# A change to a kernel

A Trainium2 kernel in raw Bass. Each change is traced through the code before it is run; then its result is given, and at the end why.

## The inputs

From the reference program:

~~~python
kernel_name = 'mk_sandwich_d2_jaxref_r8_e1bb50'
~~~

The reference program's inputs, by name, type and shape:

~~~text
L0_attn_data: float32 [2, 1024, 128]
L0_attn_W_qkv: float32 [128, 3072]
L0_attn_b_qkv: float32 [3072]
L0_attn_W_out: float32 [1024, 128]
L0_attn_b_out: float32 [128]
L0_ffn_enc_W: float32 [128, 256]
L0_ffn_enc_b: float32 [256]
L0_ffn_s2c_W: float32 [256, 64]
L0_ffn_s2c_b: float32 [64]
L0_ffn_rW1: float32 [64, 64]
L0_ffn_rb1: float32 [64]
L0_ffn_rW2: float32 [64, 8]
L0_ffn_rb2: float32 [8]
L0_ffn_We1: float32 [8, 64, 128]
L0_ffn_be1: float32 [8, 128]
L0_ffn_We2: float32 [8, 128, 64]
L0_ffn_be2: float32 [8, 64]
L0_ffn_c2s_W: float32 [64, 256]
L0_ffn_c2s_b: float32 [256]
L0_ffn_dec_W: float32 [256, 128]
L0_ffn_dec_b: float32 [128]
L0_ffn_ln_g: float32 [128]
L0_ffn_ln_b: float32 [128]
L1_attn_w_qkv: float32 [384, 128]
L1_attn_b_qkv: float32 [384]
L1_attn_w_o: float32 [128, 128]
L1_attn_b_o: float32 [128]
L1_ffn_Wr: float32 [128, 8]
L1_ffn_W1: float32 [8, 128, 512]
L1_ffn_b1: float32 [8, 512]
L1_ffn_W2: float32 [8, 512, 128]
L1_ffn_b2: float32 [8, 128]
~~~

## The kernel

This version passes the check below. Parts that the changes do not touch are left out, as marked.

~~~python
from contextlib import ExitStack
import concourse.bass as bass
from concourse import mybir
F32 = mybir.dt.float32
F32R = mybir.dt.float32r
BF16 = mybir.dt.bfloat16
ALU = mybir.AluOpType
ACT = mybir.ActivationFunctionType
X = mybir.AxisListType.X
P = 128
EPS = 1e-5
BANK = 512
TILES = BANK // P
# ... lines 14 to 22 left out
class Buffers:
    pass
# ... lines 25 to 27 left out
class Chain:
    def __init__(self, eng, sem, before=0):
        self.eng, self.sem, self.before, self.n = eng, sem, before, 0
    def link(self, ins):
        ins.then_inc(self.sem, 1)
        self.n += 1
        self.eng.wait_ge(self.sem, self.before + self.n)
def embed(nc, m, s):
    with ExitStack() as ctx:
# ... lines 37 to 40 left out
        turned = [ctx.enter_context(nc.psum_tensor(f"em_turned{c}", [P, BANK], F32)) for c in range(4)]
# ... lines 42 to 59 left out
        def _(dve):
# ... lines 61 to 77 left out
            for c in range(4):
                dve.wait_ge(s["em_hi"], c + 1)
                cols = slice(c * BANK, (c + 1) * BANK)
# ... lines 81 to 83 left out
        def _(act):
            act.wait_ge(s["eps_ready"], 1)
            for c in range(4):
                act.wait_ge(s["em_var"], c + 1)
                nc.scalar.activation(rstd[:, c, :], mv[:, c, :, 1], ACT.Sqrt,
                                     bias=m.eps[:, 0:1]).then_inc(s["em_sqrt"], 1)
            for c in range(4):
                act.wait_ge(s["em_turned"], c + 1)
                cols = slice(c * BANK, (c + 1) * BANK)
# ... lines 93 to 102 left out
def attention(nc, m, s):
    with ExitStack() as ctx:
        def sb(name, shape, dt=F32):
            return ctx.enter_context(nc.sbuf_tensor(name, shape, dt))
# ... lines 107 to 132 left out
        HALF = [slice(0, HD), slice(HD, P)]
# ... lines 134 to 165 left out
        def _(sp):
            def load_pair(p):
                cols = bass.ts(p, P)
                sp.dma_start(w_raw[:, :, :], W[:, 0:2, cols]).then_inc(s["pair_loaded"], 16)
                sp.dma_start(w_v[:, :], W[:, 2, cols]).then_inc(s["pair_loaded"], 16)
                sp.dma_start(b_qk[:, :], B[cols, 0:2]).then_inc(s["pair_loaded"], 16)
                sp.dma_start(b_v[:, :], m.inputs["b_qkv"][bass.ds(p * P + 2 * HEADS * HD, P)].partition_broadcast(P)
                             ).then_inc(s["pair_loaded"], 16)
            def next_pair(p, first=False):
                u = uses_in(p, 0, first=first)
                sp.wait_ge(s["shared_free"][u.bank("v", 1)], u.earlier("v", 1) + 1)
                load_pair(p + 1)
            def out_weights(p, first=False):
                if not first:
                    u = uses_in(p, 0)
                    sp.wait_ge(s["shared_free"][u.bank("proj", 1)], u.earlier("proj", 1) + 1)
                sp.dma_start(w_out[:, :], m.inputs["W_out"][bass.ts(p, P), :]).then_inc(s["w_out_loaded"], 16)
            def invert(p, n, u):
                st = p * 2 + n
                for c in range(2):
                    sp.wait_ge(s["shared_free"][u.bank("sum", c)], u.earlier("sum", c) + 1)
                for h in range(2):
                    sp.dma_start(sum_cols[:, h, :], row_sum[h * HD:h * HD + 1, :].rearrange("o (p j) -> o p j", j=8)
                                 ).then_inc(s["sum_cols_ready"], 16)
                sp.wait_ge(s["inverted"], st + 1)
                sp.dma_start(inv_dram[n].rearrange("h (p j) -> p h j", j=8), inv_cols[:, :, :]
                             ).then_inc(s["inv_stored"], 16)
                sp.wait_ge(s["inv_stored"], st * 16 + 16)
                wait(sp, s["normalised"], st)
# ... lines 195 to 197 left out
            def copy_leading(p, n):
                st = p * 2 + n
                for j, (what, to) in enumerate(((q_both, q_shift), (k_hi, k_hi))):
                    sp.wait_ge(s["leading_ready"], st * 4 + 2 * j + 2)
                    for h in range(2):
                        sp.dma_start(to[n][h][(HALF, OTHER)[j][h], :].bitcast(F32), what[n][h][HALF[h], :].bitcast(F32)
# ... lines 204 to 212 left out
                    out_weights(p)
            load_pair(0)
            out_weights(0, first=True)
# ... lines 216 to 221 stand in the diff
            step(PAIRS - 1, 0)
            step(PAIRS - 1, 1, last=True)
            invert(PAIRS - 1, 1, epilogue)
        @block.tensor
        def _(pe):
# ... lines 227 to 231 left out
            def project_qk(u, what, c, p, n):
                j = "qk".index(what)
                pe.wait_ge(s["w_split"], p + 1)
                out = take(u, what, c)
                cols = slice(n * 1024 + c * BANK, n * 1024 + (c + 1) * BANK)
                nc.tensor.matmul(out[:, :], w_hi[:, j, :], m.xT_hi[:, cols], start=True, stop=False)
# ... lines 238 to 240 left out
            def project_v(u, j, n):
                out = take(u, "v", j)
                for t in range(TILES):
                    tok = n * 1024 + (j * TILES + t) * P
# ... lines 245 to 280 left out
            def weigh(p, n, kt, between):
                for h in range(2):
                    pe.wait_ge(s["exp_done"][h], (p * 2 + n) * 8 + kt + 1)
                if kt == 0:
                    wait(pe, s["raw_out_ready"], p * 2 + n)
                for c in range(2):
# ... lines 287 to 289 left out
                    if c == 1:
                        last.then_inc(s["weighed"], 1)
# ... lines 292 to 302 left out
            def project_out(u, p, n):
                pe.wait_ge(s["w_out_loaded"], p * 16 + 16)
                pe.wait_ge(s["normalised"], p * 2 + n + 1)
# ... lines 306 to 339 left out
            pe.wait_ge(s["filled"], 1)
# ... lines 341 to 362 left out
        def _(act):
# ... lines 364 to 366 left out
            def leading(u, what, c, n):
                j = "qk".index(what)
                ps = got(u, what, c)
                for h in range(2):
                    to = (q_both if what == "q" else k_hi)[n][h]
                    last = nc.scalar.activation(to[HALF[h], C[c]], ps[HALF[h], :], ACT.Identity,
                                                bias=b_qk[HALF[h], j:j + 1])
# ... lines 374 to 431 left out
        def _(dve):
# ... lines 433 to 448 left out
            def values(u, n):
                bias = b_v[:, :].unsqueeze(1).broadcast_to([P, TILES, P])
# ... lines 451 to 484 left out
                nc.vector.tensor_copy(w_hi[:, :, :], w_raw[:, :, :]).then_inc(s["w_hi_ready"], 1)
# ... lines 486 to 530 left out
        def _(pool):
# ... lines 532 to 542 left out
            last.then_inc(s["filled"], 1)
            def step(p, n, first=False):
                st = p * 2 + n
                for kt in range(1, 8):
                    for h in range(2):
                        pool.wait_ge(s["exp_done"][h], st * 8 + kt + 1)
                        if kt == 1:
                            if not (first or (isinstance(p, int) and p == 0)):
                                pool.wait_ge(s["normalised"], st - 1)
# ... lines 552 to 590 left out
EXPERTS = 8
GATE_LINKS = 14
def pick_two(nc, ch, t, logits, bias, rank, weights_wanted, weights_ready, value):
    dve = ch.eng
    shape = [P, t.tiles, EXPERTS]
    def wide(a):
        return a[:, :].unsqueeze(2).broadcast_to(shape)
    ranks = rank[:, :].unsqueeze(1).broadcast_to(shape)
    if bias is None:
        ch.link(nc.vector.tensor_copy(t.logit[:, :, :], logits))
    else:
        ch.link(nc.vector.tensor_tensor(t.logit[:, :, :], logits, bias[:, :].unsqueeze(1).broadcast_to(shape), ALU.add))
    def choose(values, best, chosen):
        ch.link(nc.vector.tensor_reduce(best[:, :], values, X, ALU.max))
        ch.link(nc.vector.tensor_tensor(t.score[:, :, :], values, wide(best), ALU.is_equal))
        ch.link(nc.vector.tensor_tensor(t.score[:, :, :], t.score[:, :, :], ranks, ALU.mult))
        ch.link(nc.vector.tensor_reduce(t.first[:, :], t.score[:, :, :], X, ALU.max))
        ch.link(nc.vector.tensor_tensor(chosen[:, :, :], t.score[:, :, :], wide(t.first), ALU.is_equal))
    choose(t.logit[:, :, :], t.best1, t.chosen1)
    ch.link(nc.vector.scalar_tensor_tensor(out=t.rest[:, :, :], in0=t.chosen1[:, :, :], scalar=LEAST,
                                           in1=t.logit[:, :, :], op0=ALU.mult, op1=ALU.add))
    choose(t.rest[:, :, :], t.best2, t.chosen2)
    nc.vector.tensor_tensor(t.gap[:, :], t.best1[:, :], t.best2[:, :], ALU.subtract).then_inc(weights_wanted, 1)
    dve.wait_ge(weights_ready, value)
    ch.link(nc.vector.tensor_tensor(t.chosen1[:, :, :], t.chosen1[:, :, :], wide(t.weight1), ALU.mult))
    ch.link(nc.vector.tensor_tensor(t.chosen2[:, :, :], t.chosen2[:, :, :], wide(t.weight2), ALU.mult))
    return nc.vector.tensor_tensor(t.gates[:, :, :], t.chosen1[:, :, :], t.chosen2[:, :, :], ALU.add)
# ... lines 618 to 623 left out
def gating_buffers(sb, name, tiles):
    g = Buffers()
    g.tiles = tiles
    g.logit, g.score, g.rest, g.chosen1, g.chosen2, g.gates = (
        sb(f"{name}_{what}", [P, tiles, EXPERTS]) for what in ("logit", "score", "rest", "chosen1", "chosen2", "gates"))
    g.best1, g.best2, g.first, g.gap, g.weight1, g.weight2 = (
        sb(f"{name}_{what}", [P, tiles]) for what in ("best1", "best2", "first", "gap", "weight1", "weight2"))
    return g
M0, H0 = 64, 256
# ... lines 633 to 659 stand in the diff
        xT_hi, xT_lo = sb("xT_hi_pair", [P, PAIR], F32R), sb("xT_lo_pair", [P, PAIR], F32R)
        spikes = sb("spikes", [P, 2, PAIR])
        cont = sb("cont", [P, PAIR], F32R)
        router = sb("router", [M0, PAIR])
        mixed = sb("mixed0", [P, 2 * TILES, M0])
        gates_T = sb("gates_T", [EXPERTS, PAIR])
        moe = sb("moe", [M0, PAIR])
# ... lines 667 to 670 left out
        hidden = [sb(f"hidden0_{c}", [P, BANK]) for c in range(2)]
        part = [sb(f"part0_{c}", [P, TILES, M0]) for c in range(2)]
        def pb(name, shape):
            return ctx.enter_context(nc.psum_tensor(name, shape, F32))
        turned = [pb(f"turned0_{c}", [P, BANK]) for c in range(2)]
        narrow = [pb(f"narrow0_{c}", [P, BANK]) for c in range(2)]
        hid = [pb(f"hid0_{c}", [P, BANK]) for c in range(2)]
        eout = [pb(f"eout0_{c}", [P, BANK]) for c in range(2)]
        wide = [hid, eout]
        turned_t = [a[:, :].rearrange("p (t d) -> p t d", t=TILES) for a in turned]
        eout_t = [a[:, 0:TILES * M0].rearrange("p (t d) -> p t d", t=TILES) for a in eout]
        logits = turned[0][:, 0:2 * TILES * EXPERTS].rearrange("p (t e) -> p t e", t=2 * TILES)
# ... lines 683 to 732 stand in the diff
                    e, c = k // 2, k % 2
                    if e >= 1:
                        pe.wait_ge(s["f0_hidden"], i * STEPS + (k - 1))
                    nc.tensor.matmul(hid[c][:, :], e1_hi[:, e, :], cont[:, COLS[c]], start=True, stop=False)
                    nc.tensor.matmul(hid[c][:, :], e1_lo[:, e, :], cont[:, COLS[c]], start=False, stop=True
                                     ).then_inc(s["f0_hidden_sum"], 1)
                def expert_out(k):
                    e, c = k // 2, k % 2
                    pe.wait_ge(s["f0_hidden"], i * STEPS + (k + 1))
# ... lines 742 to 748 stand in the diff
                    pe.wait_ge(s["f0_yT"], i * 2 + (c + 1))
                    for t in range(TILES):
                        last = nc.tensor.transpose(turned_t[c][:, t, :], yT[:, c * BANK + t * P:c * BANK + (t + 1) * P],
                                                   m.ident[:, :])
                    last.then_inc(s["f0_y_turned"], 1)
                for c in range(2):
                    pe.wait_ge(s["f0_xn"], i * 2 + (c + 1))
                    for t in range(TILES):
                        last = nc.tensor.transpose(turned_t[c][:, t, :], xn[:, c * TILES + t, :], m.ident[:, :])
# ... lines 758 to 773 stand in the diff
                    pe.wait_ge(s["f0_cont_lo"], i * 2 + (c + 1))
                    nc.tensor.matmul(narrow[c][0:M0, :], r1_hi[:, :], cont[:, COLS[c]], start=True, stop=False)
                    nc.tensor.matmul(narrow[c][0:M0, :], r1_lo[:, :], cont[:, COLS[c]], start=False, stop=True
                                     ).then_inc(s["f0_router"], 1)
                    expert_hidden(c)
                for c in range(2):
# ... lines 780 to 786 stand in the diff
                    expert_out(k)
                    if k + 2 < STEPS:
                        expert_hidden(k + 2)
                    if k in (6, 7):
                        if k == 6:
                            pe.wait_ge(s["f0_gates"], i + 1)
                        c = k - 6
                        for t in range(TILES):
                            last = nc.tensor.transpose(turned[c][0:EXPERTS, t * P:(t + 1) * P],
                                                       g.gates[:, c * TILES + t, :], m.ident[:, :])
                        last.then_inc(s["f0_gates_turned"], 1)
# ... lines 798 to 804 stand in the diff
                    for t in range(TILES):
                        last = nc.tensor.matmul(narrow[c][0:M0, t * P:(t + 1) * P], mixed[:, c * TILES + t, :],
                                                m.ident[:, :], start=False, stop=t == TILES - 1,
                                                skip_group_check=True)
                    last.then_inc(s["f0_moe_sum"], 1)
# ... lines 810 to 823 stand in the diff
                    pe.wait_ge(s["f0_xn2"], i * 2 + (c + 1))
                    for t in range(TILES):
                        last = nc.tensor.transpose(turned_t[c][:, t, :], xn[:, c * TILES + t, :], m.ident[:, :])
                    last.then_inc(s["f0_x2_turned"], 1)
                for c in range(2):
                    pe.wait_ge(s["f0_xT2"], i * 2 + (c + 1))
                    nc.tensor.matmul(narrow[c][:, :], qkv_T[:, 0, :], xT2[:, COLS[c]], start=True, stop=True
                                     ).then_inc(s["f0_q"], 1)
                    for t in range(TILES):
                        tok = c * BANK + t * P
                        last = nc.tensor.matmul(wide[c][t // 2][:, (t % 2) * 256:(t % 2) * 256 + 256],
                                                xT2[:, tok:tok + P],
                                                qkv_T[:, 1:3, :].rearrange("p c d -> p (c d)"), start=True, stop=True)
                        if t % 2:
                            last.then_inc(s["f0_kv"], 1)
        @block.scalar
        def _(act):
# ... lines 841 to 846 stand in the diff
                    nc.scalar.copy(yT[:, COLS[c]], m.yT[:, bass.ds(i * PAIR + c * BANK, BANK)]).then_inc(s["f0_yT"], 1)
                norms.root(act)
                norms.root(act)
                for c in range(2):
                    act.wait_ge(s["f0_x_turned"], i * 2 + (c + 1))
                    nc.scalar.copy(xT_hi[:, COLS[c]], turned[c][:, :]).then_inc(s["f0_xT_hi"], 1)
                for c in range(2):
# ... lines 854 to 874 stand in the diff
                    if k in (8, 9):
                        c = k - 8
                        act.wait_ge(s["f0_gates_turned"], i * 2 + (c + 1))
                        nc.scalar.copy(gates_T[:, COLS[c]], turned[c][0:EXPERTS, :]).then_inc(s["f0_gates_T"], 1)
                for c in range(2):
                    act.wait_ge(s["f0_moe_sum"], i * 2 + (c + 1))
                    nc.scalar.copy(moe[:, COLS[c]], narrow[c][0:M0, :]).then_inc(s["f0_moe"], 1)
                for c in range(2):
# ... lines 883 to 889 stand in the diff
                                         ).then_inc(s["f0_decoded"], 1)
                norms.root(act)
                norms.root(act)
                norms.root(act)
                for c in range(2):
                    act.wait_ge(s["f0_x2_turned"], i * 2 + (c + 1))
                    nc.scalar.copy(xT2[:, COLS[c]], turned[c][:, :]).then_inc(s["f0_xT2"], 1)
# ... lines 897 to 917 stand in the diff
                x = m.x[:, bass.ts(i, 2 * TILES), :]
                x_tiles = [m.x[:, bass.ds(i * (2 * TILES) + t, 1), :].rearrange("p a d -> p (a d)")
                           for t in range(2 * TILES)]
                def over_rows(row):
                    return row[:, :].unsqueeze(1).broadcast_to([P, 2 * TILES, P])
                dve.wait_ge(s["f0_y_turned"], i * 2 + 2)
                ch.link(norms.norm([tile for c in range(2) for tile in tiles_of(turned_t[c])], post)[-1])
                ch.link(nc.vector.tensor_tensor(x, x, post[:, :, :], ALU.add))
                for last in norms.norm(x_tiles, xn):
                    last.then_inc(s["f0_xn"], 1)
                for c in range(2):
                    dve.wait_ge(s["f0_x_turned"], i * 2 + (c + 1))
                    dve.wait_ge(s["f0_xT_hi"], i * 2 + (c + 1))
                    nc.vector.tensor_tensor(xT_lo[:, COLS[c]], turned[c][:, :], xT_hi[:, COLS[c]].bitcast(F32),
                                            ALU.subtract).then_inc(s["f0_xT_lo"], 1)
# ... lines 933 to 942 stand in the diff
                    gate = g.gates[:, ROWS[c], e:e + 1].broadcast_to([P, TILES, M0])
                    dve.wait_ge(s["f0_eout"], i * STEPS + (k + 1))
                    to = part[c][:, :, :] if e else mixed[:, ROWS[c], :]
                    nc.vector.tensor_tensor(to, eout_t[c], gate, ALU.mult).then_inc(s["f0_part"], 1)
                    if e:
                        dve.wait_ge(s["f0_part"], i * STEPS + (k + 1))
                        ins = nc.vector.tensor_tensor(mixed[:, ROWS[c], :], mixed[:, ROWS[c], :], part[c][:, :, :],
                                                      ALU.add)
                        if e < EXPERTS - 1:
                            ch.link(ins)
                        else:
                            ins.then_inc(s["f0_mixed"], 1)
# ... lines 955 to 966 stand in the diff
                    last.then_inc(s["f0_xn2"], 1)
                assert ch.n == LINKS0, (ch.n, LINKS0)
                for c in range(2):
                    for j in range(2):
# ... lines 971 to 977 stand in the diff
HEADS1 = 8
def linear_attention(nc, m, s):
    with ExitStack() as ctx:
        w_raw = ctx.enter_context(nc.sbuf_tensor("wo_raw", [P, P], F32))
        w_ordered = ctx.enter_context(nc.sbuf_tensor("wo_ordered", [P, P], F32))
        w_T = ctx.enter_context(nc.sbuf_tensor("wo_T", [P, P], F32))
        same_head = ctx.enter_context(nc.sbuf_tensor("same_head", [P, HEADS1], F32))
        vk = ctx.enter_context(nc.sbuf_tensor("vk", [P, 2, P], F32))
        turned = ctx.enter_context(nc.psum_tensor("wo_turned", [P, P], F32))
        vk_sum = [ctx.enter_context(nc.psum_tensor(f"vk_sum{b}", [P, P], F32)) for b in range(2)]
        mix = [ctx.enter_context(nc.psum_tensor(f"mix{b}", [P, P], F32)) for b in range(2)]
        block = ctx.enter_context(nc.Block())
        @block.sync
        def _(sp):
            sp.dma_start(w_raw[:, :], m.inputs["w_o1"]).then_inc(s["wo_loaded"], 16)
        @block.tensor
        def _(pe):
            for b in range(2):
                for t in range(8):
                    kv = m.kv[:, b * 8 + t, :]
                    last = nc.tensor.matmul(vk_sum[b][:, :], kv[:, P:2 * P], kv[:, 0:P], start=t == 0, stop=t == 7)
                last.then_inc(s["vk_summed"], 1)
            pe.wait_ge(s["wo_ordered"], 1)
            nc.tensor.transpose(turned[:, :], w_ordered[:, :], m.ident[:, :]).then_inc(s["wo_turned"], 1)
            pe.wait_ge(s["wo_ready"], 1)
            for b in range(2):
                pe.wait_ge(s["vk_masked"], b + 1)
                nc.tensor.matmul(mix[b][:, :], vk[:, b, :], w_T[:, :], start=True, stop=True).then_inc(s["mixed1"], 1)
        @block.scalar
        def _(act):
            act.wait_ge(s["wo_turned"], 1)
            nc.scalar.copy(w_T[:, :], turned[:, :]).then_inc(s["wo_ready"], 1)
        @block.vector
        def _(dve):
            dve.wait_ge(s["wo_loaded"], 16)
            nc.vector.tensor_copy(w_ordered[:, :].rearrange("p (d h) -> p d h", h=HEADS1),
                                  w_raw[:, :].rearrange("p (h d) -> p d h", h=HEADS1)).then_inc(s["wo_ordered"], 1)
            nc.vector.tensor_reduce(same_head[:, :], m.ident[:, :].rearrange("p (d h) -> p h d", h=HEADS1), X, ALU.add
                                    ).then_inc(s["same_head"], 1)
            dve.wait_ge(s["same_head"], 1)
            for b in range(2):
                dve.wait_ge(s["vk_summed"], b + 1)
                nc.vector.tensor_tensor(vk[:, b, :].rearrange("p (d h) -> p d h", h=HEADS1),
                                        vk_sum[b][:, :].rearrange("p (d h) -> p d h", h=HEADS1),
                                        same_head[:, :].unsqueeze(1).broadcast_to([P, DH1, HEADS1]), ALU.mult
                                        ).then_inc(s["vk_masked"], 1)
# ... lines 1024 to 1029 left out
HC = H1 // P
# ... lines 1031 to 1034 left out
def ffn1(nc, m, s):
    with ExitStack() as ctx:
        def sb(name, shape, dt=F32):
            return ctx.enter_context(nc.sbuf_tensor(name, shape, dt))
# ... lines 1039 to 1044 left out
        post = sb("post1", [P, TILES, P])
        xn = sb("xn1", [P, TILES, P])
        xT = sb("xT1", [P, BANK])
        hidden = [sb(f"hidden1_{b}", [P, BANK]) for b in range(HC)]
# ... lines 1049 to 1052 left out
        gates_T = sb("gates_T1", [EXPERTS, BANK])
        stats, mv, rstd = sb("stats1", [P, TILES, 6]), sb("mv1", [P, TILES, 2]), sb("rstd1", [P, TILES])
        g = gating_buffers(sb, "g1", TILES)
        def pb(name, shape):
            return ctx.enter_context(nc.psum_tensor(name, shape, F32))
        turned = pb("turned1", [P, BANK])
        small = pb("small1", [P, BANK])
        hid = [pb(f"hid1_{b}", [P, BANK]) for b in range(4)]
        eout = [pb(f"eout1_{b}", [P, BANK]) for b in range(2)]
        turned_t = turned[:, :].rearrange("p (t d) -> p t d", t=TILES)
        eout_t = [e[:, :].rearrange("p (t d) -> p t d", t=TILES) for e in eout]
        logits = small[:, 0:TILES * EXPERTS].rearrange("p (t e) -> p t e", t=TILES)
# ... lines 1065 to 1070 left out
        def _(sp):
            sp.dma_start(b1[:, :, :], m.inputs["b1"].rearrange("e (c p) -> p e c", p=P)).then_inc(s["f1_loaded"], 16)
            with sp.Fori(0, CHUNKS) as i:
                sp.wait_ge(s["f1_x_out"], i + 1)
                sp.dma_start(m.out_tiles[:, bass.ts(i, TILES), :], m.x[:, bass.ts(i, TILES), :]).then_inc(s["stored"], 16)
            sp.wait_ge(s["stored"], 16 * CHUNKS)
        @block.gpsimd
        def _(pool):
            for dst, src in ((bo[:, :], m.inputs["b_o1"].partition_broadcast(P)), (wr[:, :], m.inputs["Wr"]), (b2[:, :], m.inputs["b2"])):
                pool.dma_start(dst, src).then_inc(s["f1_small_loaded"], 16)
            for e in range(EXPERTS):
                pool.wait_ge(s["w1_hi_ready"], e + 1)
                nc.gpsimd.tensor_tensor(w1_lo[:, e, :], m.w1_raw[:, e, :], w1_hi[:, e, :].bitcast(F32), ALU.subtract
                                        ).then_inc(s["w1_split"], 1)
            pool.wait_ge(s["f1_small_loaded"], 48)
        @block.tensor
        def _(pe):
            def attended(i):
                pe.wait_ge(s["f1_qT"], i + 1)
# ... lines 1090 to 1093 left out
                last.then_inc(s["f1_attended"], 1)
            def turn_x(i):
                pe.wait_ge(s["f1_xn"], i + 1)
# ... lines 1097 to 1109 left out
            def bias(i):
# ... lines 1111 to 1115 left out
            def expert_hidden(i, k):
# ... lines 1117 to 1119 left out
                cols = slice(c * P, (c + 1) * P)
# ... lines 1121 to 1165 left out
        def _(act):
# ... lines 1167 to 1179 left out
            def experts(i, first=False, last=False):
                norms = norms_of(NORMS1 if first else i * (NORMS1 + 1) + (NORMS1 - 1))
                for k in range(STEPS):
                    e, c = k // HC, k % HC
                    act.wait_ge(s["f1_hidden_sum"], i * STEPS + (k + 1))
                    if k >= HC or not first:
                        act.wait_ge(s["f1_eout"], i * STEPS + (k - HC + 1))
                    nc.scalar.activation(hidden[c][:, :], hid[c][:, :], ACT.Gelu, bias=b1[:, e, c:c + 1]
                                         ).then_inc(s["f1_hidden"], 1)
# ... lines 1189 to 1203 left out
            for e in range(EXPERTS):
                act.wait_ge(s["w1_loaded"], 32 * EXPERTS)
                nc.scalar.copy(w1_hi[:, e, :], m.w1_raw[:, e, :]).then_inc(s["w1_hi_ready"], 1)
# ... lines 1207 to 1211 left out
            act.wait_ge(s["f1_loaded"], 16)
# ... lines 1213 to 1218 left out
        def _(dve):
# ... lines 1220 to 1225 left out
            def add_attention(i, ch, norms):
                dve.wait_ge(s["f1_attended"], i + 1)
# ... lines 1228 to 1231 left out
            def normalise(i, norms):
                norms.norm(x_tiles(i), xn)[-1].then_inc(s["f1_xn"], 1)
            def split_x(i):
                dve.wait_ge(s["f1_x_turned"], i + 1)
                dve.wait_ge(s["f1_xT_hi"], i + 1)
                nc.vector.tensor_tensor(chunk_cols(m.xT_lo, i), turned[:, :], chunk_cols(m.xT_hi, i).bitcast(F32),
                                        ALU.subtract).then_inc(s["f1_xT_lo"], 1)
            def find_gates(i, ch):
                dve.wait_ge(s["f1_logits"], i + 1)
                pick_two(nc, ch, g, logits, None, m.rank, s["f1_gap"], s["f1_weights"], i + 1).then_inc(s["f1_gates"], 1)
                assert ch.n == FRONT_LINKS, (ch.n, FRONT_LINKS)
            def tail(i, before):
# ... lines 1244 to 1246 left out
                nc.vector.tensor_tensor(x_of(i), x_of(i), final[:, :, :], ALU.add).then_inc(s["f1_x_out"], 1)
                assert ch.n == TAIL_LINKS, (ch.n, TAIL_LINKS)
            def experts(i, first=False, last=False):
# ... lines 1250 to 1254 left out
                dve.wait_ge(s["f1_gates"], i + 1)
# ... lines 1256 to 1258 left out
                for e in range(EXPERTS):
                    gate = gates[:, :, e:e + 1].broadcast_to([P, TILES, P])
                    dve.wait_ge(s["f1_eout"], i * STEPS + (e + 1) * HC)
                    nc.vector.tensor_tensor(part[:, :, :], eout_t[e % 2], gate, ALU.mult).then_inc(s["f1_part"], 1)
                    dve.wait_ge(s["f1_part"], i * EXPERTS + (e + 1))
                    if e == 0:
                        dve.wait_ge(s["f1_bias"], i + 1)
                        nc.vector.tensor_tensor(mixed[:, :, :], turned_t, part[:, :, :], ALU.add
                                                ).then_inc(s["f1_biased"], 1)
                        dve.wait_ge(s["f1_biased"], i + 1)
# ... lines 1269 to 1281 left out
            dve.wait_ge(s["f1_small_loaded"], 48)
# ... lines 1283 to 1299 left out
SHORT = ["data", "W_qkv", "b_qkv", "W_out", "b_out_row", "enc_W", "enc_b", "s2c_W", "s2c_b", "rW1", "rb1", "rW2", "rb2",
         "We1", "be1", "We2", "be2", "c2s_W", "c2s_b", "dec_W", "dec_b", "ln_g", "ln_b",
         "w_qkv1", "b_qkv1", "w_o1", "b_o1", "Wr", "W1", "b1", "W2", "b2"]
SEMAPHORES = """
bias_loaded cleared em_dve em_hi em_lo em_sqrt em_turned em_var em_xn eps_ready f0_cont f0_cont_hi f0_cont_lo
# ... lines 1305 to 1317 stand in the diff
    m = Buffers()
    m.inputs = inputs
    m.out_tiles = out.rearrange("n (t p) d -> p (n t) d", p=P)
    with ExitStack() as ctx:
        def sb(name, shape, dt=F32):
            return ctx.enter_context(nc.sbuf_tensor(name, shape, dt))
# ... lines 1324 to 1326 left out
            s[name] = [ctx.enter_context(nc.semaphore(f"{name}{i}")) for i in range(count)]
        m.x = sb("x", [P, 16, P])
        m.xT = sb("xT", [P, 2048])
# ... lines 1330 to 1343 stand in the diff
        linear_attention(nc, m, s)
        ffn1(nc, m, s)
def kernel(**inputs):
# ... lines 1347 to 1351 left out
    for name, short in zip(INPUTS, SHORT):
        a = _np.ascontiguousarray(inputs[name])
# ... lines 1354 to 1359 left out
~~~

## The check

Each version is built for the chip and then run in the instruction-level simulator with its race detector on. The run must end, and the outputs must be finite and agree with the reference within bounds. A version can fail by a data race, a semaphore race, a deadlock, NaN or inf, wrong values, a read of memory that it has not written, or a refusal by the build. The simulator fills memory that was never written with NaN and refuses most reads of bytes that still belong to an earlier tile.

## Change 1, to the kernel above

~~~diff
--- before.py
+++ after.py
@@ -216,6 +216,7 @@
             copy_leading(0, 0)
             step(0, 0, first=True)
             step(0, 1)
+            load_ffn0_weights(sp, m, s)
             with sp.Fori(1, PAIRS - 1) as p:
                 step(p, 0)
                 step(p, 1)
@@ -633,27 +634,55 @@
 PAIR = 2 * BANK
 NORMS0 = 5
 LINKS0 = NORMS0 * 2 + GATE_LINKS + 2 * (EXPERTS - 1) + 5
+def ffn0_weights(nc, m, sb):
+    w = m.ffn0 = Buffers()
+    w.enc_raw, w.s2c = sb("enc_raw", [P, H0]), sb("s2c", [P, 2, M0])
+    w.r1_raw, w.e1_raw = sb("r1_raw", [P, M0]), sb("e1_raw", [P, EXPERTS, P])
+    w.r2, w.e2, w.e2_bias = sb("r2", [M0, EXPERTS]), sb("e2", [P, EXPERTS, M0]), sb("e2_bias", [EXPERTS, M0])
+    w.c2s, w.dec = sb("c2s", [M0, H0]), sb("dec", [P, 2, P])
+    w.enc_b, w.c2s_b = sb("enc_b", [P, 2]), sb("c2s_b", [P, 2])
+    w.s2c_b, w.r1_b = sb("s2c_b", [M0, 1]), sb("r1_b", [M0, 1])
+    w.e1_b, w.r2_b = sb("e1_b", [P, EXPERTS]), sb("r2_b", [P, EXPERTS])
+    w.dec_b, w.ln_g, w.ln_b = sb("dec_b", [P, P]), sb("ln_g", [P, P]), sb("ln_b", [P, P])
+    w.qkv_raw = sb("qkv_raw", [P, 3, P])
+    w.q_b, w.kv_b = sb("q_b", [P, 1]), sb("kv_b", [P, 2 * P])
+FFN0_LOADS = 23
+def load_ffn0_weights(sp, m, s):
+    w = m.ffn0
+    def load(dst, src):
+        sp.dma_start(dst, src).then_inc(s["f0_loaded"], 16)
+    load(w.enc_raw[:, :], m.inputs["enc_W"])
+    load(w.s2c[:, :, :], m.inputs["s2c_W"].rearrange("(c p) n -> p c n", p=P))
+    for half in range(2):
+        rows = slice(half * M0, (half + 1) * M0)
+        load(w.r1_raw[rows, :], m.inputs["rW1"])
+        load(w.e1_raw[rows, :, :], m.inputs["We1"].rearrange("e m h -> m e h"))
+    load(w.r2[:, :], m.inputs["rW2"])
+    load(w.e2[:, :, :], m.inputs["We2"].rearrange("e h m -> h e m"))
+    load(w.e2_bias[:, :], m.inputs["be2"])
+    load(w.c2s[:, :], m.inputs["c2s_W"])
+    load(w.dec[:, :, :], m.inputs["dec_W"].rearrange("(c p) n -> p c n", p=P))
+    load(w.qkv_raw[:, :, :], m.inputs["w_qkv1"].rearrange("(c p) d -> p c d", p=P))
+    load(w.enc_b[:, :], m.inputs["enc_b"].rearrange("(c p) -> p c", p=P))
+    load(w.c2s_b[:, :], m.inputs["c2s_b"].rearrange("(c p) -> p c", p=P))
+    load(w.s2c_b[:, :], m.inputs["s2c_b"].unsqueeze(1))
+    load(w.r1_b[:, :], m.inputs["rb1"].unsqueeze(1))
+    load(w.e1_b[:, :], m.inputs["be1"].rearrange("e p -> p e"))
+    load(w.r2_b[:, :], m.inputs["rb2"].partition_broadcast(P))
+    load(w.dec_b[:, :], m.inputs["dec_b"].partition_broadcast(P))
+    load(w.ln_g[:, :], m.inputs["ln_g"].partition_broadcast(P))
+    load(w.ln_b[:, :], m.inputs["ln_b"].partition_broadcast(P))
+    load(w.q_b[:, :], m.inputs["b_qkv1"][0:P].unsqueeze(1))
+    load(w.kv_b[:, :], m.inputs["b_qkv1"][P:3 * P].partition_broadcast(P))
 def ffn0(nc, m, s):
     with ExitStack() as ctx:
         def sb(name, shape, dt=F32):
             return ctx.enter_context(nc.sbuf_tensor(name, shape, dt))
-        enc_raw, enc_hi, enc_lo = sb("enc_raw", [P, H0]), sb("enc_hi", [P, H0], F32R), sb("enc_lo", [P, H0], F32R)
-        s2c = sb("s2c", [P, 2, M0])
-        r1_raw, r1_hi, r1_lo = sb("r1_raw", [P, M0]), sb("r1_hi", [P, M0], F32R), sb("r1_lo", [P, M0], F32R)
-        e1_raw = sb("e1_raw", [P, EXPERTS, P])
+        w = m.ffn0
+        enc_hi, enc_lo = sb("enc_hi", [P, H0], F32R), sb("enc_lo", [P, H0], F32R)
+        r1_hi, r1_lo = sb("r1_hi", [P, M0], F32R), sb("r1_lo", [P, M0], F32R)
         e1_hi, e1_lo = sb("e1_hi", [P, EXPERTS, P], F32R), sb("e1_lo", [P, EXPERTS, P], F32R)
-        r2 = sb("r2", [M0, EXPERTS])
-        e2 = sb("e2", [P, EXPERTS, M0])
-        e2_bias = sb("e2_bias", [EXPERTS, M0])
-        c2s = sb("c2s", [M0, H0])
-        dec = sb("dec", [P, 2, P])
-        enc_b, c2s_b = sb("enc_b", [P, 2]), sb("c2s_b", [P, 2])
-        s2c_b, r1_b = sb("s2c_b", [M0, 1]), sb("r1_b", [M0, 1])
-        e1_b = sb("e1_b", [P, EXPERTS])
-        r2_b = sb("r2_b", [P, EXPERTS])
-        dec_b, ln_g, ln_b = sb("dec_b", [P, P]), sb("ln_g", [P, P]), sb("ln_b", [P, P])
-        qkv_raw, qkv_T = sb("qkv_raw", [P, 3, P]), sb("qkv_T", [P, 3, P])
-        q_b, kv_b = sb("q_b", [P, 1]), sb("kv_b", [P, 2 * P])
+        qkv_T = sb("qkv_T", [P, 3, P])
         yT = sb("yT_pair", [P, PAIR])
         post = sb("post", [P, 2 * TILES, P])
         xn = sb("xn", [P, 2 * TILES, P])
@@ -683,50 +712,30 @@
         COLS = [slice(0, BANK), slice(BANK, PAIR)]
         ROWS = [slice(0, TILES), slice(TILES, 2 * TILES)]
         STEPS = 2 * EXPERTS
-        LOADS = 23
         block = ctx.enter_context(nc.Block())
         @block.sync
         def _(sp):
-            def load(dst, src):
-                sp.dma_start(dst, src).then_inc(s["f0_loaded"], 16)
-            load(enc_raw[:, :], m.inputs["enc_W"])
-            load(s2c[:, :, :], m.inputs["s2c_W"].rearrange("(c p) n -> p c n", p=P))
-            for half in range(2):
-                rows = slice(half * M0, (half + 1) * M0)
-                load(r1_raw[rows, :], m.inputs["rW1"])
-                load(e1_raw[rows, :, :], m.inputs["We1"].rearrange("e m h -> m e h"))
-            load(r2[:, :], m.inputs["rW2"])
-            load(e2[:, :, :], m.inputs["We2"].rearrange("e h m -> h e m"))
-            load(e2_bias[:, :], m.inputs["be2"])
-            load(c2s[:, :], m.inputs["c2s_W"])
-            load(dec[:, :, :], m.inputs["dec_W"].rearrange("(c p) n -> p c n", p=P))
-            load(qkv_raw[:, :, :], m.inputs["w_qkv1"].rearrange("(c p) d -> p c d", p=P))
-            load(enc_b[:, :], m.inputs["enc_b"].rearrange("(c p) -> p c", p=P))
-            load(c2s_b[:, :], m.inputs["c2s_b"].rearrange("(c p) -> p c", p=P))
-            load(s2c_b[:, :], m.inputs["s2c_b"].unsqueeze(1))
-            load(r1_b[:, :], m.inputs["rb1"].unsqueeze(1))
-            load(e1_b[:, :], m.inputs["be1"].rearrange("e p -> p e"))
-            load(r2_b[:, :], m.inputs["rb2"].partition_broadcast(P))
-            load(dec_b[:, :], m.inputs["dec_b"].partition_broadcast(P))
-            load(ln_g[:, :], m.inputs["ln_g"].partition_broadcast(P))
-            load(ln_b[:, :], m.inputs["ln_b"].partition_broadcast(P))
-            load(q_b[:, :], m.inputs["b_qkv1"][0:P].unsqueeze(1))
-            load(kv_b[:, :], m.inputs["b_qkv1"][P:3 * P].partition_broadcast(P))
             for e in range(EXPERTS):
                 sp.dma_start(m.w1_raw[:, e, :], m.inputs["W1"][e]).then_inc(s["w1_loaded"], 16)
                 sp.dma_start(m.w2[:, e, :, :], m.inputs["W2"][e].rearrange("(c p) d -> p c d", p=P)).then_inc(s["w1_loaded"], 16)
         @block.gpsimd
         def _(pool):
             nc.gpsimd.memset(e1_lo[M0:P, :, :].bitcast(F32), 0.0)
-            nc.gpsimd.memset(r1_lo[M0:P, :].bitcast(F32), 0.0).then_inc(s["f0_zeros"], 1)
+            nc.gpsimd.memset(r1_lo[M0:P, :].bitcast(F32), 0.0).then_inc(s["f0_split"], 1)
+            pool.wait_ge(s["f0_split"], 1)
+            pool.wait_ge(s["f0_w_hi"], 1)
+            for n, (lo, raw, hi) in enumerate(((enc_lo[:, :], w.enc_raw[:, :], enc_hi[:, :]),
+                                               (r1_lo[0:M0, :], w.r1_raw[0:M0, :], r1_hi[0:M0, :]),
+                                               (e1_lo[0:M0, :, :], w.e1_raw[0:M0, :, :], e1_hi[0:M0, :, :]))):
+                nc.gpsimd.tensor_tensor(lo, raw, hi.bitcast(F32), ALU.subtract).then_inc(s["f0_split"], 1)
+                if n < 2:
+                    pool.wait_ge(s["f0_split"], n + 2)
         @block.tensor
         def _(pe):
-            pe.wait_ge(s["f0_loaded"], 16 * LOADS)
+            pe.wait_ge(s["f0_loaded"], 16 * FFN0_LOADS)
             for c in range(3):
-                last = nc.tensor.transpose(turned[0][:, c * P:(c + 1) * P], qkv_raw[:, c, :], m.ident[:, :])
+                last = nc.tensor.transpose(turned[0][:, c * P:(c + 1) * P], w.qkv_raw[:, c, :], m.ident[:, :])
             last.then_inc(s["qkv_turned"], 1)
-            pe.wait_ge(s["f0_zeros"], 1)
-            pe.wait_ge(s["f0_split"], 1)
             pe.wait_ge(s["qkv_T_ready"], 1)
             with pe.Fori(0, 2) as i:
                 def expert_hidden(k):
@@ -742,7 +751,7 @@
                     if e >= 1:
                         pe.wait_ge(s["f0_part"], i * STEPS + (k - 1))
                     for t in range(TILES):
-                        last = nc.tensor.matmul(eout_t[c][:, t, :], hidden[c][:, t * P:(t + 1) * P], e2[:, e, :],
+                        last = nc.tensor.matmul(eout_t[c][:, t, :], hidden[c][:, t * P:(t + 1) * P], w.e2[:, e, :],
                                                 start=True, stop=True)
                     last.then_inc(s["f0_eout"], 1)
                 for c in range(2):
@@ -758,16 +767,17 @@
                     last.then_inc(s["f0_x_turned"], 1)
                 for c in range(2):
                     pe.wait_ge(s["f0_xT_lo"], i * 2 + (c + 1))
+                    pe.wait_ge(s["f0_split"], 4)
                     for j in range(2):
-                        w, out = slice(j * P, (j + 1) * P), wide[c][j][:, :]
-                        nc.tensor.matmul(out, enc_hi[:, w], xT_hi[:, COLS[c]], start=True, stop=False)
-                        nc.tensor.matmul(out, enc_hi[:, w], xT_lo[:, COLS[c]], start=False, stop=False)
-                        nc.tensor.matmul(out, enc_lo[:, w], xT_hi[:, COLS[c]], start=False, stop=True
+                        cols, out = slice(j * P, (j + 1) * P), wide[c][j][:, :]
+                        nc.tensor.matmul(out, enc_hi[:, cols], xT_hi[:, COLS[c]], start=True, stop=False)
+                        nc.tensor.matmul(out, enc_hi[:, cols], xT_lo[:, COLS[c]], start=False, stop=False)
+                        nc.tensor.matmul(out, enc_lo[:, cols], xT_hi[:, COLS[c]], start=False, stop=True
                                          ).then_inc(s["f0_enc"], 1)
                 for c in range(2):
                     for j in range(2):
                         pe.wait_ge(s["f0_spikes"], i * 4 + (2 * c + j + 1))
-                        last = nc.tensor.matmul(narrow[c][0:M0, :], s2c[:, j, :], spikes[:, j, COLS[c]],
+                        last = nc.tensor.matmul(narrow[c][0:M0, :], w.s2c[:, j, :], spikes[:, j, COLS[c]],
                                                 start=j == 0, stop=j == 1)
                     last.then_inc(s["f0_cont"], 1)
                 for c in range(2):
@@ -780,7 +790,7 @@
                     pe.wait_ge(s["f0_tanh"], i * 2 + (c + 1))
                     for t in range(TILES):
                         j = c * TILES + t
-                        last = nc.tensor.matmul(logits[:, j, :], router[:, j * P:(j + 1) * P], r2[:, :],
+                        last = nc.tensor.matmul(logits[:, j, :], router[:, j * P:(j + 1) * P], w.r2[:, :],
                                                 start=True, stop=True)
                 last.then_inc(s["f0_logits"], 1)
                 for k in range(STEPS):
@@ -798,7 +808,7 @@
                     if k in (10, 11):
                         c = k - 10
                         pe.wait_ge(s["f0_gates_T"], i * 2 + (c + 1))
-                        nc.tensor.matmul(narrow[c][0:M0, :], e2_bias[:, :], gates_T[:, COLS[c]], start=True,
+                        nc.tensor.matmul(narrow[c][0:M0, :], w.e2_bias[:, :], gates_T[:, COLS[c]], start=True,
                                          stop=False, skip_group_check=True)
                 for c in range(2):
                     pe.wait_ge(s["f0_mixed"], i * 2 + (c + 1))
@@ -810,14 +820,14 @@
                 for c in range(2):
                     pe.wait_ge(s["f0_moe"], i * 2 + (c + 1))
                     for j in range(2):
-                        nc.tensor.matmul(wide[c][j][:, :], c2s[:, j * P:(j + 1) * P], moe[:, COLS[c]],
+                        nc.tensor.matmul(wide[c][j][:, :], w.c2s[:, j * P:(j + 1) * P], moe[:, COLS[c]],
                                          start=True, stop=True).then_inc(s["f0_enc2"], 1)
                 for c in range(2):
                     pe.wait_ge(s["f0_spikes2"], i * 4 + (2 * c + 2))
                     for t in range(TILES):
                         tok = c * BANK + t * P
                         for j in range(2):
-                            last = nc.tensor.matmul(turned_t[c][:, t, :], spikes[:, j, tok:tok + P], dec[:, j, :],
+                            last = nc.tensor.matmul(turned_t[c][:, t, :], spikes[:, j, tok:tok + P], w.dec[:, j, :],
                                                     start=j == 0, stop=j == 1)
                     last.then_inc(s["f0_dec"], 1)
                 for c in range(2):
@@ -841,6 +851,9 @@
             act.wait_ge(s["qkv_turned"], 1)
             nc.scalar.copy(qkv_T[:, :, :], turned[0][:, 0:3 * P].rearrange("p (c d) -> p c d", c=3)
                            ).then_inc(s["qkv_T_ready"], 1)
+            nc.scalar.copy(enc_hi[:, :], w.enc_raw[:, :])
+            nc.scalar.copy(r1_hi[:, :], w.r1_raw[:, :])
+            nc.scalar.copy(e1_hi[:, :, :], w.e1_raw[:, :, :]).then_inc(s["f0_w_hi"], 1)
             with act.Fori(0, 2) as i:
                 norms = Norms(nc, None, m.carrier, s["f0_var"], s["f0_root"], m.eps, stats, mv, rstd, i * NORMS0)
                 for c in range(2):
@@ -854,21 +867,21 @@
                     for j in range(2):
                         act.wait_ge(s["f0_enc"], i * 4 + (2 * c + j + 1))
                         nc.scalar.activation(spikes[:, j, COLS[c]], wide[c][j][:, :], ACT.Sigmoid,
-                                             bias=enc_b[:, j:j + 1]).then_inc(s["f0_spikes"], 1)
+                                             bias=w.enc_b[:, j:j + 1]).then_inc(s["f0_spikes"], 1)
                 for c in range(2):
                     act.wait_ge(s["f0_cont"], i * 2 + (c + 1))
-                    nc.scalar.activation(cont[0:M0, COLS[c]], narrow[c][0:M0, :], ACT.Identity, bias=s2c_b[:, 0:1]
+                    nc.scalar.activation(cont[0:M0, COLS[c]], narrow[c][0:M0, :], ACT.Identity, bias=w.s2c_b[:, 0:1]
                                          ).then_inc(s["f0_cont_hi"], 1)
                 for c in range(2):
                     act.wait_ge(s["f0_router"], i * 2 + (c + 1))
-                    nc.scalar.activation(router[:, COLS[c]], narrow[c][0:M0, :], ACT.Tanh, bias=r1_b[:, 0:1]
+                    nc.scalar.activation(router[:, COLS[c]], narrow[c][0:M0, :], ACT.Tanh, bias=w.r1_b[:, 0:1]
                                          ).then_inc(s["f0_tanh"], 1)
                 for k in range(STEPS):
                     e, c = k // 2, k % 2
                     act.wait_ge(s["f0_hidden_sum"], i * STEPS + (k + 1))
                     if e >= 1:
                         act.wait_ge(s["f0_eout"], i * STEPS + (k - 1))
-                    nc.scalar.activation(hidden[c][:, :], hid[c][:, :], ACT.Relu, bias=e1_b[:, e:e + 1]
+                    nc.scalar.activation(hidden[c][:, :], hid[c][:, :], ACT.Relu, bias=w.e1_b[:, e:e + 1]
                                          ).then_inc(s["f0_hidden"], 1)
                     if k == 1:
                         weigh_two(nc, act, g, s["f0_gap"], s["f0_weights"], i + 1)
@@ -883,7 +896,7 @@
                     for j in range(2):
                         act.wait_ge(s["f0_enc2"], i * 4 + (2 * c + j + 1))
                         nc.scalar.activation(spikes[:, j, COLS[c]], wide[c][j][:, :], ACT.Sigmoid,
-                                             bias=c2s_b[:, j:j + 1]).then_inc(s["f0_spikes2"], 1)
+                                             bias=w.c2s_b[:, j:j + 1]).then_inc(s["f0_spikes2"], 1)
                 for c in range(2):
                     act.wait_ge(s["f0_dec_sum"], i * 2 + (c + 1))
                     nc.scalar.activation(decoded[:, ROWS[c], :], decoded[:, ROWS[c], :], ACT.Sigmoid
@@ -897,21 +910,14 @@
                 for c in range(2):
                     act.wait_ge(s["f0_q"], i * 2 + (c + 1))
                     nc.scalar.activation(m.qT[:, bass.ds(i * PAIR + c * BANK, BANK)], narrow[c][:, :], ACT.Identity,
-                                         bias=q_b[:, 0:1]).then_inc(s["f0_qT"], 1)
+                                         bias=w.q_b[:, 0:1]).then_inc(s["f0_qT"], 1)
         @block.vector
         def _(dve):
-            dve.wait_ge(s["f0_loaded"], 16 * LOADS)
-            nc.vector.tensor_copy(enc_hi[:, :], enc_raw[:, :])
-            nc.vector.tensor_copy(r1_hi[:, :], r1_raw[:, :])
-            nc.vector.tensor_copy(e1_hi[:, :, :], e1_raw[:, :, :]).then_inc(s["f0_w_hi"], 1)
             for e in range(EXPERTS):
-                nc.vector.memset(m.rank[:, e:e + 1], float(EXPERTS - e))
-            dve.wait_ge(s["f0_w_hi"], 1)
-            nc.vector.tensor_tensor(enc_lo[:, :], enc_raw[:, :], enc_hi[:, :].bitcast(F32), ALU.subtract)
-            nc.vector.tensor_tensor(r1_lo[0:M0, :], r1_raw[0:M0, :], r1_hi[0:M0, :].bitcast(F32), ALU.subtract)
-            nc.vector.tensor_tensor(e1_lo[0:M0, :, :], e1_raw[0:M0, :, :], e1_hi[0:M0, :, :].bitcast(F32), ALU.subtract
-                                    ).then_inc(s["f0_split"], 1)
-            dve.wait_ge(s["f0_split"], 1)
+                last = nc.vector.memset(m.rank[:, e:e + 1], float(EXPERTS - e))
+            last.then_inc(s["rank_ready"], 1)
+            dve.wait_ge(s["rank_ready"], 1)
+            dve.wait_ge(s["f0_loaded"], 16 * FFN0_LOADS)
             with dve.Fori(0, 2) as i:
                 ch = Chain(dve, s["f0_dve"], i * LINKS0)
                 norms = Norms(nc, ch, m.carrier, s["f0_var"], s["f0_root"], m.eps, stats, mv, rstd, i * NORMS0)
@@ -933,10 +939,10 @@
                 for c in range(2):
                     dve.wait_ge(s["f0_cont_hi"], i * 2 + (c + 1))
                     nc.vector.scalar_tensor_tensor(out=cont[M0:P, COLS[c]], in0=narrow[c][0:M0, :],
-                                                   scalar=s2c_b[:, 0:1], in1=cont[0:M0, COLS[c]].bitcast(F32),
+                                                   scalar=w.s2c_b[:, 0:1], in1=cont[0:M0, COLS[c]].bitcast(F32),
                                                    op0=ALU.add, op1=ALU.subtract).then_inc(s["f0_cont_lo"], 1)
                 dve.wait_ge(s["f0_logits"], i + 1)
-                pick_two(nc, ch, g, logits, r2_b, m.rank, s["f0_gap"], s["f0_weights"], i + 1).then_inc(s["f0_gates"], 1)
+                pick_two(nc, ch, g, logits, w.r2_b, m.rank, s["f0_gap"], s["f0_weights"], i + 1).then_inc(s["f0_gates"], 1)
                 dve.wait_ge(s["f0_gates"], i + 1)
                 for k in range(STEPS):
                     e, c = k // 2, k % 2
@@ -955,12 +961,12 @@
                 for c in range(2):
                     dve.wait_ge(s["f0_dec"], i * 2 + (c + 1))
                     nc.vector.tensor_tensor(decoded[:, ROWS[c], :], turned_t[c],
-                                            dec_b[:, :].unsqueeze(1).broadcast_to([P, TILES, P]), ALU.add
+                                            w.dec_b[:, :].unsqueeze(1).broadcast_to([P, TILES, P]), ALU.add
                                             ).then_inc(s["f0_dec_sum"], 1)
                 dve.wait_ge(s["f0_decoded"], i * 2 + 2)
                 ch.link(norms.norm(tiles_of(decoded), post)[-1])
-                ch.link(nc.vector.tensor_tensor(post[:, :, :], post[:, :, :], over_rows(ln_g), ALU.mult))
-                ch.link(nc.vector.tensor_tensor(post[:, :, :], post[:, :, :], over_rows(ln_b), ALU.add))
+                ch.link(nc.vector.tensor_tensor(post[:, :, :], post[:, :, :], over_rows(w.ln_g), ALU.mult))
+                ch.link(nc.vector.tensor_tensor(post[:, :, :], post[:, :, :], over_rows(w.ln_b), ALU.add))
                 ch.link(norms.norm(tiles_of(post), decoded)[-1])
                 ch.link(nc.vector.tensor_tensor(x, x, decoded[:, :, :], ALU.add))
                 for last in norms.norm(x_tiles, xn):
@@ -971,7 +977,7 @@
                         dve.wait_ge(s["f0_kv"], i * 4 + (2 * c + j + 1))
                         nc.vector.tensor_tensor(m.kv[:, bass.ds(i * (2 * TILES) + (4 * c + 2 * j), 2), :],
                                                 wide[c][j][:, :].rearrange("p (t d) -> p t d", t=2),
-                                                kv_b[:, :].unsqueeze(1).broadcast_to([P, 2, 2 * P]), ALU.add
+                                                w.kv_b[:, :].unsqueeze(1).broadcast_to([P, 2, 2 * P]), ALU.add
                                                 ).then_inc(s["f0_kv_read"], 1)
 D1 = P
 DH1 = 16
@@ -1305,13 +1311,13 @@
 f0_dec f0_dec_sum f0_decoded f0_dve f0_enc f0_enc2 f0_eout f0_gap f0_gates f0_gates_T f0_gates_turned
 f0_hidden f0_hidden_sum f0_kv f0_kv_read f0_loaded f0_logits f0_mixed f0_moe f0_moe_sum f0_part f0_q f0_qT
 f0_root f0_router f0_spikes f0_spikes2 f0_split f0_tanh f0_var f0_w_hi f0_weights f0_x2_turned f0_xT2 f0_xT_hi
-f0_xT_lo f0_x_turned f0_xn f0_xn2 f0_yT f0_y_turned f0_zeros f1_attended f1_bias f1_biased f1_dve f1_eout
-f1_front f1_gap f1_gates f1_gates_T f1_gates_turned f1_hidden f1_hidden_sum f1_loaded f1_logits f1_part f1_qT
-f1_root f1_small_loaded f1_tail f1_var f1_weights f1_xT_hi f1_xT_lo f1_x_out f1_x_turned f1_xn filled ident0
+f0_xT_lo f0_x_turned f0_xn f0_xn2 f0_yT f0_y_turned f1_attended f1_bias f1_biased f1_dve f1_eout f1_front
+f1_gap f1_gates f1_gates_T f1_gates_turned f1_hidden f1_hidden_sum f1_loaded f1_logits f1_part f1_qT f1_root
+f1_small_loaded f1_tail f1_var f1_weights f1_xT_hi f1_xT_lo f1_x_out f1_x_turned f1_xn filled ident0
 ident_ready inv_stored inv_sum_ready inverted leading_copied leading_ready mix_ready mixed1 neg_max_ready
-normalised pair_loaded qkv_T_ready qkv_turned raw_out_ready same_head stored sum_cols_ready vk_masked
-vk_summed w1_hi_ready w1_loaded w1_split w_hi_ready w_out_loaded w_split weighed wo_loaded wo_ordered wo_ready
-wo_turned yT_clear
+normalised pair_loaded qkv_T_ready qkv_turned rank_ready raw_out_ready same_head stored sum_cols_ready
+vk_masked vk_summed w1_hi_ready w1_loaded w1_split w_hi_ready w_out_loaded w_split weighed wo_loaded
+wo_ordered wo_ready wo_turned yT_clear
 """.split()
 SEMAPHORE_LISTS = {'x_loaded': 4, 'shared_free': 2, 'shared_full': 2, 'exp_done': 2, 'scores_ready': 2, 'keys_added': 2}
 def build(nc, inputs, out):
@@ -1330,14 +1336,15 @@
         m.xT_hi = sb("xT_hi", [P, 2048], F32R)
         m.xT_lo = sb("xT_lo", [P, 2048], F32R)
         m.yT = sb("yT", [P, 2048])
-        m.kv = sb("kv", [P, 16, 2 * P])
-        m.mix = sb("mix", [P, 4, P])
         m.qT = m.xT
         m.ident, m.ident_bf = sb("ident", [P, P]), sb("ident_bf", [P, P], BF16)
         m.ones, m.eps, m.rank = sb("ones", [P, P]), sb("eps", [P, 1]), sb("rank", [P, EXPERTS])
         m.b_out, m.carrier = sb("b_out", [P, 1]), sb("carrier", [P, 1])
+        ffn0_weights(nc, m, sb)
         embed(nc, m, s)
         attention(nc, m, s)
+        m.kv = sb("kv", [P, 16, 2 * P])
+        m.mix = sb("mix", [P, 4, P])
         m.w1_raw = sb("w1_raw", [P, EXPERTS, H1])
         m.w2 = sb("w2", [P, EXPERTS, HC, P])
         ffn0(nc, m, s)
~~~

### Trace

1. Diff, hunk by hunk.
 - Attention `sp`: `load_ffn0_weights(sp, m, s)` between `step(0, 1)` and the `Fori`.
 - `ffn0_weights` allocates raw weights and biases under `m.ffn0`. The loader carries the 23 loads on `f0_loaded`.
 - `ffn0` keeps only the hi/lo buffers and `qkv_T`.
 - SP loses its loads. Pool does the lo subtractions, counting on `f0_split`, and `f0_zeros` goes.
 - PE drops two waits before its loop and gains `f0_split` >= 4 before the encoder. Its local `w` becomes `cols`, and operands become `w.*`.
 - ACT gains three hi copies with `f0_w_hi`, and its biases become `w.*`.
 - DVE loses the splits and gains `rank_ready`.
 - The semaphore list swaps `f0_zeros` for `rank_ready`.
 - `build`: `m.kv` and `m.mix` move after `attention`, and the weights are allocated before `embed`.

2. Does the load count still match? enc, s2c: 2. Two halves of r1 and e1: 6. r2, e2, e2_bias: 9. c2s, dec, qkv: 12. enc_b, c2s_b, s2c_b, r1_b, e1_b: 17. r2_b, dec_b, ln_g, ln_b: 21. q_b, kv_b: 23. `FFN0_LOADS = 23`, so the waits ask for 368. The call stands outside the `Fori`, so it issues once. Waiting for the whole total leaves no partial mix of completions that could satisfy it, which is the hazard the Trainium skill's DMA page describes for a shared semaphore.

3. Could those DMAs hit live memory? The destinations come from `build`'s own `sb` before `embed`, so neither `embed` nor `attention` scratch can share them. No wait is added on SP, so none of the attention waits can be blocked by a cycle through these loads. Their completion may lie beyond the attention block. The first reader, PE's `w.qkv_raw`, and DVE's bias operands are both behind `f0_loaded` >= 368.

4. Does ACT read raw weights too early? It has no direct wait on `f0_loaded`. PE waits for 368, then transposes, and the last transpose increments `qkv_turned`. ACT has `act.wait_ge(s["qkv_turned"], 1)` before its `qkv_T` copy, and the new copies follow. So `enc_raw`, `r1_raw` and `e1_raw` have landed. All 128 partitions of `r1_raw` and `e1_raw` are written, by rows 0:64 and 64:128, so the full copies read no NaN. An fp32 to F32R copy on ACT is an ordinary SBUF operation, the kind `w1_hi` uses.

5. Pool sequence with numbers: memset `e1_lo[64:128]`, then memset `r1_lo[64:128]` raises `f0_split` to 1. Pool waits for 1, then for `f0_w_hi` 1. n=0 writes `enc_lo`, giving 2, and waits 2. n=1 writes `r1_lo[0:64]`, giving 3, and waits 3. n=2 writes `e1_lo[0:64]`, giving 4. Could the value 4 leave an earlier write open? Each preceding subtraction is explicitly waited for. The `e1_lo` memset precedes the one carrying the increment. The Trainium skill's GPSIMD page warns that the Q7 cores are not held together between instructions, but every core takes its own share of both memsets in order, and the second completes only when all eight have signalled. So value 1 covers both.

6. Does `f0_w_hi` cover all three hi buffers? It sits on the third ACT copy. The Trainium skill's TensorE page calls ACT strict FIFO, so the increment follows the first two. Pool then reads hi and raw; the raw data's order comes through ACT, PE and `f0_loaded`. All operands are SBUF, legal for GpSimd, and both inputs share partitions. The lo rows 64:128 stay zero and the hi rows are duplicated, so `cont`'s hi and lo halves multiply the same values as before.

7. Does PE use a weight before `f0_split` >= 4? Trip i=0: the y transposes and x transposes read `yT`, `xn` and `m.ident` only. The wait comes before the first `enc_hi` matmul at c=0. Router and `expert_hidden` follow later in the same queue. The hi buffers are covered too, since Pool reached 4 only after ACT's increment. At i=1 the value is still 4 and nothing raises it again. No deadlock: ACT's copies need `qkv_turned`, which PE issues before anything that needs Pool.

8. PSUM reuse: `turned[0]` holds the qkv transposes until ACT's copy raises `qkv_T_ready`. PE keeps its wait for that, so removing the other two does not expose the bank.

9. DVE: eight memsets write `m.rank`, the last raises `rank_ready` to 1, and DVE waits for it. `pick_two` reads the rank much later. The removed wait on `f0_split` ordered buffers DVE no longer writes or reads, and `m.rank`, which `rank_ready` now covers. `r2_b`, `dec_b`, `ln_g`, `ln_b`, `kv_b` and `s2c_b` are behind DVE's own 368 wait. Initial semaphore values match: `f0_split` has only Pool as writer, and `f0_dve` and `LINKS0` keep their links.

10. ACT bias operands such as `w.enc_b` come after `qkv_turned`, hence after all loads. The PE rename avoids a local `w` that would shadow the buffers object; the loop now assigns `cols`, and `w` resolves to `m.ffn0`.

11. Space: the weights are 14460 bytes per partition. During attention 16384 + 2048 = 18432 bytes leave, so that phase shrinks. In `ffn0` the same buffers are live as before. `ffn1` grows by 14460 bytes; its full total cannot be formed since some allocations and `H1` are left out. The printed buffers suggest it holds less scratch than `ffn0`, which has `spikes` at 8192 bytes and many 4096-byte pair buffers.

12. `m.kv` and `m.mix` now lie over former scratch. Printed uses of `m.kv` are the DVE writes at the end of `ffn0` and PE reads in `linear_attention`. `m.mix` has no printed use before attention ends; the left-out lines of `embed` and `attention` cannot be checked. The area was already handed to `w1_raw` after attention, so reuse across that block boundary is not a new kind of access.

13. Semaphores: one name out, one in, `f0_w_hi` and `f0_split` kept, so the number is unchanged.

14. Forecast: no fault was found. The riskiest new access is ACT's read of raw weights loaded a whole phase earlier, closed by `act.wait_ge(s["qkv_turned"], 1)` behind PE's `pe.wait_ge(s["f0_loaded"], 16 * FFN0_LOADS)`. The lo halves are closed by `pe.wait_ge(s["f0_split"], 4)`. What remains is unseen use of `m.mix` and the size of `ffn1`. A pass is expected.

Verdict before the run: it passes the check (chance of passing: 88 in 100).

### Result

The version passed the check.

## Why change 1 passed

A near version failed with a data race:

~~~text
RaceCondition: Serialization hazard (Pool instruction with Q7 core 0 writing SBUF partitions 64-79 then Pool instruction with Q7 core 4 writing SBUF partitions 64-79): the earlier instruction is Pool instruction #248 and engine Pool is only synchronized with Pool instructions through #246 when the current instruction issues; two Q7 cores both reading, or both writing, the same 16 SBUF partitions at the same time can corrupt data and hang the Pool engine (seen on trn2 hardware). Make the Pool engine wait for the earlier instruction's completion before it issues the current one.
Earlier instruction:
[cut]
~~~

From that version to this one:

~~~diff
--- before.py
+++ after.py
@@ -723,10 +723,12 @@
             nc.gpsimd.memset(e1_lo[M0:P, :, :].bitcast(F32), 0.0)
             nc.gpsimd.memset(r1_lo[M0:P, :].bitcast(F32), 0.0).then_inc(s["f0_split"], 1)
+            pool.wait_ge(s["f0_split"], 1)
             pool.wait_ge(s["f0_w_hi"], 1)
-            for lo, raw, hi in ((enc_lo[:, :], w.enc_raw[:, :], enc_hi[:, :]),
-                                (r1_lo[0:M0, :], w.r1_raw[0:M0, :], r1_hi[0:M0, :]),
-                                (e1_lo[0:M0, :, :], w.e1_raw[0:M0, :, :], e1_hi[0:M0, :, :])):
-                last = nc.gpsimd.tensor_tensor(lo, raw, hi.bitcast(F32), ALU.subtract)
-            last.then_inc(s["f0_split"], 1)
+            for n, (lo, raw, hi) in enumerate(((enc_lo[:, :], w.enc_raw[:, :], enc_hi[:, :]),
+                                               (r1_lo[0:M0, :], w.r1_raw[0:M0, :], r1_hi[0:M0, :]),
+                                               (e1_lo[0:M0, :, :], w.e1_raw[0:M0, :, :], e1_hi[0:M0, :, :]))):
+                nc.gpsimd.tensor_tensor(lo, raw, hi.bitcast(F32), ALU.subtract).then_inc(s["f0_split"], 1)
+                if n < 2:
+                    pool.wait_ge(s["f0_split"], n + 2)
         @block.tensor
         def _(pe):
@@ -766,5 +768,5 @@
                 for c in range(2):
                     pe.wait_ge(s["f0_xT_lo"], i * 2 + (c + 1))
-                    pe.wait_ge(s["f0_split"], 2)
+                    pe.wait_ge(s["f0_split"], 4)
                     for j in range(2):
                         cols, out = slice(j * P, (j + 1) * P), wide[c][j][:, :]
~~~

The easiest place to break is Pool's move from memsets starting at partition 64 to subtractions starting at 0. Q7 cores are counted from an operand's start partition. In the memsets of `e1_lo[M0:P, :, :]` and `r1_lo[M0:P, :]`, core 0 writes partitions 64-79. In the subtraction into `enc_lo[:, :]`, starting at 0, core 4 writes them. The buffers differ, so no byte overlaps. The rule, stated by the message, is that two cores must not both write the same 16 partitions at once.

The near version had only `pool.wait_ge(s["f0_w_hi"], 1)` in between. ACT raises that after the loads and PE's transposes, and nothing on that path waits for the memsets. Hence "Q7 core 0 writing SBUF partitions 64-79 then ... Q7 core 4". The earlier instruction, #248, is likely the `r1_lo` memset, since Pool was synchronized only through #246.

Here `pool.wait_ge(s["f0_split"], 1)` waits for that memset. The `e1_lo` memset before it is covered too, since each core finishes its share of that one first. The three subtractions all start at 0 and keep one core map, so the message does not show that the `n + 2` waits were needed. The kernel before the change ran these subtractions on DVE, so no Pool pair of this kind followed the memsets within `ffn0`.

The trace in hindsight. The forecast was right. Step 5 decided it: it found the wait for `f0_split` 1 and argued that it covers both memsets. It treated the GPSIMD warning as a matter of order and completion, and did not say that a start at 64 gives partitions 64-79 to core 0 while a start at 0 gives them to core 4. Step 14 then named ACT's raw reads as the riskiest access, not this one. The recounts hold: 23 loads, 368, 14460 and 18432 bytes, and `f0_split` ending at 4. Steps 11 and 12 rested partly on left-out lines (the size of `ffn1`, uses of `m.kv` and `m.mix`); the result settles both for the build and the simulator, not for a chip.

To carry over. When work moves to Pool, map Q7 cores from each operand's start partition.
